# Host-side pre-layout of x and the weights with direct loads, a reordered prologue, and the FFN stage moved one trip later in the pipeline

A Trainium2 kernel in raw Bass for eight cores, reviewed for correctness before it was run.

## The reference

~~~python
import numpy as np
import jax
import jax.numpy as jnp
def _softmax(x, axis=-1):
    return jax.nn.softmax(x, axis=axis)
def _gelu(x):
    return jax.nn.gelu(x, approximate=True)
def _silu(x):
    return jax.nn.silu(x)
def _sigmoid(x):
    return jax.nn.sigmoid(x)
def _layernorm(x, axis=-1, eps=1e-5):
    m = jnp.mean(x, axis=axis, keepdims=True)
    v = jnp.var(x, axis=axis, keepdims=True)
    return (x - m) / jnp.sqrt(v + eps)
def _scatter_add(tgt, idx, src, axis=0):
    return tgt.at[idx].add(src)
def _segment_sum(src, seg, n):
    return jax.ops.segment_sum(src, seg, n)
kernel_name = 'mk_seq_postln_d1_jaxref_1024_7c282a'
def setup_inputs(seed: int = 0):
    np.random.seed(seed)
    _w = jnp.asarray
    def _L0_attn_setup():
        import jax, jax.numpy as jnp
        import numpy as np
        DIM = 1024
        NUM_HEADS = 16
        NUM_KV_HEADS = 2
        HEAD_DIM = DIM // NUM_HEADS
        REPEATS = NUM_HEADS // NUM_KV_HEADS
        WINDOW = 256
        HALF = WINDOW // 2
        BATCH, SEQ = (2, 2048)
        key = jax.random.key(seed)
        ks = jax.random.split(key, 9)
        sc = 1.0 / np.sqrt(DIM)
        return {'x': jax.random.normal(ks[0], (BATCH, SEQ, DIM), jnp.float32), 'Wq': jax.random.normal(ks[1], (DIM, NUM_HEADS * HEAD_DIM), jnp.float32) * sc, 'bq': jax.random.normal(ks[2], (NUM_HEADS * HEAD_DIM,), jnp.float32) * 0.01, 'Wk': jax.random.normal(ks[3], (DIM, NUM_KV_HEADS * HEAD_DIM), jnp.float32) * sc, 'bk': jax.random.normal(ks[4], (NUM_KV_HEADS * HEAD_DIM,), jnp.float32) * 0.01, 'Wv': jax.random.normal(ks[5], (DIM, NUM_KV_HEADS * HEAD_DIM), jnp.float32) * sc, 'bv': jax.random.normal(ks[6], (NUM_KV_HEADS * HEAD_DIM,), jnp.float32) * 0.01, 'Wo': jax.random.normal(ks[7], (DIM, DIM), jnp.float32) * sc, 'bo': jax.random.normal(ks[8], (DIM,), jnp.float32) * 0.01}
    _L0_attn_in = _L0_attn_setup()
    def _L0_ffn_setup():
        import jax, jax.numpy as jnp
        import numpy as np
        OUT_FEATURES = 512
        IN_FEATURES = 512
        def _unfold_tt(G1, G2):
            W = jnp.einsum('abcd,cefg->abefdg', G1, G2)
            return W.reshape(OUT_FEATURES, IN_FEATURES)
        key = jax.random.key(seed)
        ks = jax.random.split(key, 5)
        std = np.sqrt(2.0 / IN_FEATURES).astype(np.float32)
        x = jax.random.normal(ks[0], (8, 4096, 2 * IN_FEATURES), dtype=jnp.float32)
        G1_R = jax.random.uniform(ks[1], (1, 32, 4, 32), jnp.float32, -std, std)
        G2_R = jax.random.uniform(ks[2], (4, 16, 1, 16), jnp.float32, -std, std)
        G1_I = jax.random.uniform(ks[3], (1, 32, 4, 32), jnp.float32, -std, std)
        G2_I = jax.random.uniform(ks[4], (4, 16, 1, 16), jnp.float32, -std, std)
        bias_real = jnp.zeros((OUT_FEATURES,), jnp.float32)
        bias_imag = jnp.zeros((OUT_FEATURES,), jnp.float32)
        return {'x': x, 'G1_R': G1_R, 'G2_R': G2_R, 'G1_I': G1_I, 'G2_I': G2_I, 'bias_real': bias_real, 'bias_imag': bias_imag}
    _L0_ffn_in = _L0_ffn_setup()
    _d = {
        "L0_attn_x": _L0_attn_in["x"],
        "L0_attn_Wq": _L0_attn_in["Wq"],
        "L0_attn_bq": _L0_attn_in["bq"],
        "L0_attn_Wk": _L0_attn_in["Wk"],
        "L0_attn_bk": _L0_attn_in["bk"],
        "L0_attn_Wv": _L0_attn_in["Wv"],
        "L0_attn_bv": _L0_attn_in["bv"],
        "L0_attn_Wo": _L0_attn_in["Wo"],
        "L0_attn_bo": _L0_attn_in["bo"],
        "L0_ffn_G1_R": _L0_ffn_in["G1_R"],
        "L0_ffn_G2_R": _L0_ffn_in["G2_R"],
        "L0_ffn_G1_I": _L0_ffn_in["G1_I"],
        "L0_ffn_G2_I": _L0_ffn_in["G2_I"],
        "L0_ffn_bias_real": _L0_ffn_in["bias_real"],
        "L0_ffn_bias_imag": _L0_ffn_in["bias_imag"],
    }
    _x0 = _d["L0_attn_x"]
    _d["L0_attn_x"] = jax.random.normal(jax.random.fold_in(jax.random.key(seed), 1), (16, 2048, 1024), dtype=_x0.dtype)
    del _x0
    return _d
def reference(L0_attn_x, L0_attn_Wq, L0_attn_bq, L0_attn_Wk, L0_attn_bk, L0_attn_Wv, L0_attn_bv, L0_attn_Wo, L0_attn_bo, L0_ffn_G1_R, L0_ffn_G2_R, L0_ffn_G1_I, L0_ffn_G2_I, L0_ffn_bias_real, L0_ffn_bias_imag):
    def _L0_attn_ref(x, Wq, bq, Wk, bk, Wv, bv, Wo, bo):
        import jax, jax.numpy as jnp
        import numpy as np
        DIM = 1024
        NUM_HEADS = 16
        NUM_KV_HEADS = 2
        HEAD_DIM = DIM // NUM_HEADS
        REPEATS = NUM_HEADS // NUM_KV_HEADS
        WINDOW = 256
        HALF = WINDOW // 2
        BATCH, SEQ = (2, 2048)
        b, s, _ = x.shape
        q = (x @ Wq + bq).reshape(b, s, NUM_HEADS, HEAD_DIM).transpose(0, 2, 1, 3)
        k = (x @ Wk + bk).reshape(b, s, NUM_KV_HEADS, HEAD_DIM).transpose(0, 2, 1, 3)
        v = (x @ Wv + bv).reshape(b, s, NUM_KV_HEADS, HEAD_DIM).transpose(0, 2, 1, 3)
        kp = jnp.pad(k, ((0, 0), (0, 0), (HALF, HALF), (0, 0)))
        vp = jnp.pad(v, ((0, 0), (0, 0), (HALF, HALF), (0, 0)))
        idx = jnp.arange(s)[:, None] + jnp.arange(WINDOW)[None, :]
        k_win = kp[:, :, idx]
        v_win = vp[:, :, idx]
        qg = q.reshape(b, NUM_KV_HEADS, REPEATS, s, HEAD_DIM)
        scores = jnp.einsum('bgrsd,bgswd->bgrsw', qg, k_win)
        probs = jax.nn.softmax(scores, axis=-1)
        out = jnp.einsum('bgrsw,bgswd->bgrsd', probs, v_win)
        out = out.reshape(b, NUM_HEADS, s, HEAD_DIM).transpose(0, 2, 1, 3).reshape(b, s, DIM)
        return out @ Wo + bo
    def _L0_ffn_ref(x, G1_R, G2_R, G1_I, G2_I, bias_real, bias_imag):
        import jax, jax.numpy as jnp
        import numpy as np
        OUT_FEATURES = 512
        IN_FEATURES = 512
        def _unfold_tt(G1, G2):
            W = jnp.einsum('abcd,cefg->abefdg', G1, G2)
            return W.reshape(OUT_FEATURES, IN_FEATURES)
        W_real = _unfold_tt(G1_R, G2_R)
        W_imag = _unfold_tt(G1_I, G2_I)
        x_real, x_imag = jnp.split(x, 2, axis=-1)
        out_real = x_real @ W_real.T - x_imag @ W_imag.T + bias_real
        out_imag = x_real @ W_imag.T + x_imag @ W_real.T + bias_imag
        return jnp.concatenate([out_real, out_imag], axis=-1)
    x = L0_attn_x
    x = _layernorm(x + _L0_attn_ref(x, L0_attn_Wq, L0_attn_bq, L0_attn_Wk, L0_attn_bk, L0_attn_Wv, L0_attn_bv, L0_attn_Wo, L0_attn_bo), axis=-1)
    x = _layernorm(x + _L0_ffn_ref(x, L0_ffn_G1_R, L0_ffn_G2_R, L0_ffn_G1_I, L0_ffn_G2_I, L0_ffn_bias_real, L0_ffn_bias_imag), axis=-1)
    return x
~~~

## The kernel before

This version passed the check below.

~~~python
import numpy as np
import ml_dtypes
import concourse.bass as bass
import concourse.mybir as mybir
from concourse.ap import AP
from concourse.bass_utils import run_bass_kernel_spmd
F32 = mybir.dt.float32
BF16 = mybir.dt.bfloat16
AF = mybir.ActivationFunctionType
ALU = mybir.AluOpType
D = 1024
NT = 32
SEQT = 16
NG = 8
EPS = 1e-5
SHIFT = -32.0
KTW = 18 * 128
VBW = 18 * 130
PAIRS = [(0, 0), (0, 1), (2, 0), (2, 1), (1, 0), (1, 1)]
EXPOS = {0: 0, 2: 2048, 1: 4096}
def build_nc():
    nc = bass.Bass("TRN2", target_bir_lowering=False)
    def dram_in(name, shape, dt=F32):
        return nc.dram_tensor(name, shape, dt, kind="ExternalInput").ap()
    x_d = dram_in("x", [NT * 128, D])
    wq_d = dram_in("wq", [D, D])
    bq_d = dram_in("bq", [128, 8])
    wk_d = dram_in("wk", [D, 128])
    bk_d = dram_in("bk", [128, 1])
    wv_d = dram_in("wv", [D, 128])
    bv_d = dram_in("bv", [128])
    wo_d = dram_in("wo", [D, D])
    bo_d = dram_in("bo", [D])
    g1_d = [dram_in("g1r", [128, 32]), dram_in("g1i", [128, 32])]
    g2_d = [dram_in("g2r", [4, 256]), dram_in("g2i", [4, 256])]
    beta_d = dram_in("beta", [D])
    mask_d = dram_in("mask", [128, 256], BF16)
    dmask_d = dram_in("dmask", [128, 512], BF16)
    y_d = nc.dram_tensor("y", [NT * 128, D], F32, kind="ExternalOutput").ap()
    def sb(name, cols, dt):
        return nc.alloc_sbuf_tensor(name, [128, cols], dt).ap()
    wq_sb = sb("wq_sb", 8192, BF16)
    wo_sb = sb("wo_sb", 8192, BF16)
    wk_sb = sb("wk_sb", 1024, BF16)
    wv_sb = sb("wv_sb", 1024, BF16)
    wrt = sb("wrt", 2048, BF16)
    wit = sb("wit", 2048, BF16)
    witn = sb("witn", 2048, BF16)
    x_bf = sb("x_bf", 4 * D, BF16)
    XT = sb("XT", 2 * 4096, BF16)
    QT = sb("QT", 2 * 4096, BF16)
    KT = sb("KT", 2 * KTW, BF16)
    VB = sb("VB", 2 * VBW, BF16)
    EX = sb("EX", 2 * 6144, BF16)
    attn = sb("attn", 2 * D, BF16)
    attnT = sb("attnT", 2 * D, BF16)
    xr = sb("xr", 4 * D, F32)
    x1 = sb("x1", 2 * D, BF16)
    x1T = sb("x1T", 2 * D, BF16)
    xb = sb("xb", 4 * D, F32)
    Rrec = sb("Rrec", 16, F32)
    st1 = sb("st1", 12, F32)
    st2 = sb("st2", 12, F32)
    mv1 = sb("mv1", 4, F32)
    mv2 = sb("mv2", 4, F32)
    ln1 = sb("ln1", 2, F32)
    ln2 = sb("ln2", 2, F32)
    rs1 = sb("rs1", 2, F32)
    rs2 = sb("rs2", 2, F32)
    bq_sb = sb("bq_sb", 8, F32)
    bk_sb = sb("bk_sb", 1, F32)
    bv_b = sb("bv_b", 128, F32)
    bo_b = sb("bo_b", D, F32)
    beta_b = sb("beta_b", D, F32)
    shift = sb("shift", 1, F32)
    eps = sb("eps", 1, F32)
    mask = sb("mask_s", 256, BF16)
    dmask = sb("dmask_s", 512, BF16)
    g1b = sb("g1b", 64, BF16)
    g2b = sb("g2b", 512, BF16)
    pS = nc.alloc_psum_tensor("pS", [128, 1024], F32).ap()
    pA = nc.alloc_psum_tensor("pA", [128, 1024], F32).ap()
    pW = [nc.alloc_psum_tensor(f"pW{i}", [128, 512], F32).ap() for i in range(4)]
    def ap(base, offset, dims):
        return AP(base.tensor, offset, dims)
    def sem(name):
        return nc.alloc_semaphore(name)
    d_const = sem("d_const")
    d_gates = sem("d_gates")
    d_wkv = sem("d_wkv")
    d_wq = [sem("d_wq0"), sem("d_wq1")]
    d_wo = sem("d_wo")
    d_xbf = [sem(f"d_xbf{i}") for i in range(4)]
    d_xr = [sem(f"d_xr{i}") for i in range(4)]
    d_y = [sem(f"d_y{i}") for i in range(4)]
    d_xt = [sem(f"d_xt{i}") for i in range(8)]
    d_at = [sem(f"d_at{i}") for i in range(2)]
    d_x1t = [sem(f"d_x1t{i}") for i in range(2)]
    pe_w = sem("pe_w")
    pe_s = sem("pe_s")
    pe_a = sem("pe_a")
    act_w = sem("act_w")
    act_e = sem("act_e")
    act_ln = sem("act_ln")
    act_r1 = sem("act_r1")
    act_r2 = sem("act_r2")
    dve_i = sem("dve_i")
    dve_g = sem("dve_g")
    dve_w = sem("dve_w")
    dve_m = sem("dve_m")
    dve_n = sem("dve_n")
    dve_rc = sem("dve_rc")
    dve_st = sem("dve_st")
    dve_v1 = sem("dve_v1")
    dve_v2 = sem("dve_v2")
    dve_x1 = sem("dve_x1")
    dve_o = sem("dve_o")
    gp_i = sem("gp_i")
    gp_r = sem("gp_r")
    gp_b = sem("gp_b")
    wlist = [("G", n) for n in range(8)]
    wlist += [("K", 0), ("V", 0)] + [("Q", n) for n in range(8)]
    for i in range(NT + 2):
        g, j = i // 4, i % 4
        qkv = g + 1 < NG
        if qkv:
            wlist.append(("Q", (g + 1) * 8 + 2 * j))
        if qkv:
            wlist.append(("Q", (g + 1) * 8 + 2 * j + 1))
        if 0 <= i - 2:
            wlist += [("F", 2 * (i - 2)), ("F", 2 * (i - 2) + 1)]
        if 0 <= i - 1 < NT:
            wlist += [("O", 2 * (i - 1)), ("O", 2 * (i - 1) + 1)]
        if qkv:
            if j == 0:
                wlist.append(("K", g + 1))
            wlist.append(("V", (g + 1) * 4 + j))
    wpos = {u: n for n, u in enumerate(wlist)}
    by_act = ("G", "Q", "K")
    wempty = []
    n_act = n_dve = 0
    for u in wlist:
        if u[0] in by_act:
            n_act += 1
            wempty.append((act_w, n_act))
        else:
            n_dve += 1
            wempty.append((dve_w, n_dve))
    def emptied(u):
        return wempty[wpos[u]]
    def vready(t):
        return emptied(("V", 0 if t < 4 else t))
    def bank(u):
        return pW[wpos[u] % 4]
    with nc.Block() as blk:
        @blk.sync
        def _(sp):
            sp.dma_start(mask, mask_d).then_inc(d_const, 16)
            sp.dma_start(dmask, dmask_d).then_inc(d_const, 16)
            sp.dma_start(bq_sb, bq_d).then_inc(d_const, 16)
            sp.dma_start(bk_sb, bk_d).then_inc(d_const, 16)
            sp.dma_start(bv_b, ap(bv_d, 0, [[0, 128], [1, 128]])).then_inc(d_const, 16)
            sp.dma_start(bo_b, ap(bo_d, 0, [[0, 128], [1, D]])).then_inc(d_const, 16)
            sp.dma_start(beta_b, ap(beta_d, 0, [[0, 128], [1, D]])).then_inc(d_const, 16)
            def load_r(t):
                sp.dma_start(xr[:, t % 4 * D:(t % 4 + 1) * D],
                             x_d[t * 128:(t + 1) * 128, :]).then_inc(d_xr[t % 4], 16)
            def xt(t):
                sp.wait_ge(d_xbf[t % 4], (t // 4 + 1) * 16)
                if t >= 8:
                    sp.wait_ge(pe_w, wpos[("V", t - 8 if t >= 12 else 0)] + 1)
                    sp.wait_ge(pe_w, wpos[("Q", (t // 4 - 2) * 8 + 7)] + 1)
                sp.dma_start_transpose(ap(XT, t % 8 * 1024, [[8192, 128], [128, 8], [1, 128]]),
                                       x_bf[:, t % 4 * D:(t % 4 + 1) * D]).then_inc(d_xt[t % 8], 16)
            def attn_t(p):
                sp.wait_ge(dve_n, 2 * p + 2)
                if p >= 2:
                    sp.wait_ge(pe_w, wpos[("O", 2 * (p - 2) + 1)] + 1)
                sp.dma_start_transpose(ap(attnT, p % 2 * D, [[2 * D, 128], [128, 8], [1, 128]]),
                                       attn[:, p % 2 * D:(p % 2 + 1) * D]).then_inc(d_at[p % 2], 16)
            def x1_t(r):
                sp.wait_ge(dve_x1, r + 1)
                if r >= 2:
                    sp.wait_ge(pe_w, wpos[("F", 2 * (r - 2) + 1)] + 1)
                sp.dma_start_transpose(ap(x1T, r % 2 * D, [[2 * D, 128], [128, 8], [1, 128]]),
                                       x1[:, r % 2 * D:(r % 2 + 1) * D]).then_inc(d_x1t[r % 2], 16)
            for t in range(4):
                xt(t)
            for t in range(4):
                load_r(t)
            for t in range(4, 8):
                xt(t)
            for s in range(NT + 2):
                p, r = s - 1, s - 2
                if r >= 0:
                    x1_t(r)
                if 0 <= p < NT:
                    attn_t(p)
                if 0 <= r and r + 4 < NT:
                    load_r(r + 4)
                if s + 8 < NT:
                    xt(s + 8)
                if r >= 0:
                    sp.wait_ge(dve_o, r + 1)
                    sp.dma_start(y_d[r * 128:(r + 1) * 128, :],
                                 xb[:, r % 4 * D:(r % 4 + 1) * D]).then_inc(d_y[r % 4], 16)
            for s in range(4):
                sp.wait_ge(d_y[s], NT // 4 * 16)
        @blk.gpsimd
        def _(gp):
            for m in range(2):
                gp.dma_start(g1b[:, m * 32:(m + 1) * 32], g1_d[m]).then_inc(d_gates, 16)
                gp.dma_start(g2b[:, m * 256:(m + 1) * 256],
                             ap(g2_d[m], 0, [[256, 4], [0, 32], [1, 256]])).then_inc(d_gates, 16)
            def load_x(t):
                gp.dma_start(x_bf[:, t % 4 * D:(t % 4 + 1) * D],
                             x_d[t * 128:(t + 1) * 128, :]).then_inc(d_xbf[t % 4], 16)
            for t in range(4):
                load_x(t)
            gp.dma_start(ap(wk_sb, 0, [[1024, 128], [128, 8], [1, 128]]),
                         ap(wk_d, 0, [[128, 128], [128 * 128, 8], [1, 128]])).then_inc(d_wkv, 16)
            gp.dma_start(ap(wv_sb, 0, [[1024, 128], [128, 8], [1, 128]]),
                         ap(wv_d, 0, [[128, 128], [128 * 128, 8], [1, 128]])).then_inc(d_wkv, 16)
            for h in range(2):
                for c in range(8):
                    gp.dma_start(wq_sb[:, c * 1024 + h * 512:c * 1024 + (h + 1) * 512],
                                 wq_d[c * 128:(c + 1) * 128, h * 512:(h + 1) * 512]).then_inc(d_wq[h], 16)
            gp.memset(KT[:, 0:128], 0.0)
            gp.memset(KT[:, 17 * 128:19 * 128], 0.0)
            gp.memset(KT[:, 35 * 128:36 * 128], 0.0).then_inc(gp_i, 1)
            for t in range(4, 8):
                gp.wait_ge(d_xt[(t - 4) % 8], ((t - 4) // 8 + 1) * 16)
                load_x(t)
            for c in range(8):
                gp.dma_start(wo_sb[:, c * 1024:(c + 1) * 1024], wo_d[c * 128:(c + 1) * 128, :]).then_inc(d_wo, 16)
            for t in range(8, 12):
                gp.wait_ge(d_xt[(t - 4) % 8], ((t - 4) // 8 + 1) * 16)
                load_x(t)
            gp.wait_ge(d_const, 7 * 16)
            for i in range(NT + 2):
                t = i + 11
                if 12 <= t < NT:
                    gp.wait_ge(d_xt[(t - 4) % 8], ((t - 4) // 8 + 1) * 16)
                    load_x(t)
                if i < NT:
                    gp.wait_ge(d_xr[i % 4], (i // 4 + 1) * 16)
                    gp.tensor_tensor(xr[:, i % 4 * D:(i % 4 + 1) * D], xr[:, i % 4 * D:(i % 4 + 1) * D],
                                     bo_b, ALU.add).then_inc(gp_r, 1)
                r = i - 2
                if r >= 0:
                    gp.wait_ge(dve_x1, r + 1)
                    if r >= 4:
                        gp.wait_ge(d_y[r % 4], r // 4 * 16)
                    gp.tensor_tensor(xb[:, r % 4 * D:(r % 4 + 1) * D], x1[:, r % 2 * D:(r % 2 + 1) * D],
                                     beta_b, ALU.add).then_inc(gp_b, 1)
        @blk.tensor
        def _(pe):
            def take_w(u):
                n = wpos[u]
                if n >= 4:
                    pe.wait_ge(*wempty[n - 4])
                return pW[n % 4]
            def gates(n):
                m, dc = n // 4, n % 4
                if dc == 0:
                    pe.wait_ge(dve_g, m + 1)
                p = take_w(("G", n))
                for e in range(16):
                    i = pe.matmul(p[:, e * 32:(e + 1) * 32],
                                  EX[:, e * 512 + dc * 128:e * 512 + (dc + 1) * 128],
                                  g1b[:, m * 32:(m + 1) * 32], start=True, stop=True)
                i.then_inc(pe_w, 1)
            def rhs_x(g, c):
                return ap(XT, g % 2 * 4096 + c * 128, [[8192, 128], [1024, 4], [1, 128]])
            def k_proj(g):
                p = take_w(("K", g))
                for c in range(8):
                    i = pe.matmul(p, wk_sb[:, c * 128:(c + 1) * 128], rhs_x(g, c), start=c == 0, stop=c == 7)
                i.then_inc(pe_w, 1)
            def v_tile(p, col, t):
                for c in range(8):
                    i = pe.matmul(p[:, col:col + 128],
                                  XT[:, t // 4 % 2 * 4096 + t % 4 * 1024 + c * 128:
                                     t // 4 % 2 * 4096 + t % 4 * 1024 + (c + 1) * 128],
                                  wv_sb[:, c * 128:(c + 1) * 128], start=c == 0, stop=c == 7)
                return i
            def q_proj(n):
                g, t = n // 8, n % 8
                p = take_w(("Q", n))
                for c in range(8):
                    i = pe.matmul(p, wq_sb[:, c * 1024 + t * 128:c * 1024 + (t + 1) * 128], rhs_x(g, c),
                                  start=c == 0, stop=c == 7)
                i.then_inc(pe_w, 1)
            def scores(s, k):
                c, pair = PAIRS[k]
                n = 6 * s + k
                if n >= 1:
                    pe.wait_ge(act_e, n)
                b, sl = s // SEQT, s % SEQT
                for gq in range(2):
                    i = pe.matmul(pS[:, gq * 512:(gq + 1) * 512],
                                  KT[64 * gq:64 * gq + 64, b * KTW + (sl + c) * 128:b * KTW + (sl + c + 1) * 128],
                                  ap(QT, 64 * gq * 8192 + s // 4 % 2 * 4096 + pair * 2048 + s % 4 * 128,
                                     [[8192, 64], [512, 4], [1, 128]]),
                                  start=True, stop=True, tile_position=(64 * gq, 0))
                i.then_inc(pe_s, 1)
            def av(p, pair):
                b, sl = p // SEQT, p % SEQT
                if pair == 0:
                    pe.wait_ge(dve_m, 2 * p + 2)
                    pe.wait_ge(act_e, 6 * p + 6)
                    pe.wait_ge(*vready(min(p + 1, b * SEQT + SEQT - 1)))
                if 2 * p + pair >= 1:
                    pe.wait_ge(dve_n, 2 * p + pair)
                for gq in range(2):
                    for c in range(3):
                        for hh in range(4):
                            e0 = p % 2 * 6144 + EXPOS[c] + pair * 1024 + gq * 512 + hh * 128
                            v0 = b * VBW + (sl + c) * 130 + gq * 65
                            i = pe.matmul(pA[:, gq * 512 + hh * 65:gq * 512 + (hh + 1) * 65],
                                          EX[:, e0:e0 + 128], VB[:, v0:v0 + 65],
                                          start=c == 0 and hh == 0, stop=c == 2 and hh == 3)
                i.then_inc(pe_a, 1)
            def ffn(r, half):
                if half == 0:
                    pe.wait_ge(d_x1t[r % 2], (r // 2 + 1) * 16)
                    if r == 0:
                        pe.wait_ge(*emptied(("G", 7)))
                        pe.wait_ge(dve_g, 6)
                p = take_w(("F", 2 * r + half))
                for c in range(8):
                    if half == 0:
                        w = wrt if c < 4 else witn
                    else:
                        w = wit if c < 4 else wrt
                    i = pe.matmul(p, x1T[:, r % 2 * D + c * 128:r % 2 * D + (c + 1) * 128],
                                  w[:, c % 4 * 512:(c % 4 + 1) * 512], start=c == 0, stop=c == 7)
                i.then_inc(pe_w, 1)
            def wo(p, half):
                if half == 0:
                    pe.wait_ge(d_at[p % 2], (p // 2 + 1) * 16)
                    if p == 0:
                        pe.wait_ge(d_wo, 8 * 16)
                ps = take_w(("O", 2 * p + half))
                for c in range(8):
                    i = pe.matmul(ps, attnT[:, p % 2 * D + c * 128:p % 2 * D + (c + 1) * 128],
                                  wo_sb[:, c * 1024 + half * 512:c * 1024 + (half + 1) * 512],
                                  start=c == 0, stop=c == 7)
                i.then_inc(pe_w, 1)
            pe.wait_ge(d_gates, 4 * 16)
            for n in range(8):
                gates(n)
            pe.wait_ge(d_wkv, 2 * 16)
            for t in range(4):
                pe.wait_ge(d_xt[t], 16)
            k_proj(0)
            p = take_w(("V", 0))
            for t in range(4):
                i = v_tile(p, t * 128, t)
            i.then_inc(pe_w, 1)
            for n in range(8):
                if n % 4 == 0:
                    pe.wait_ge(d_wq[n // 4], 8 * 16)
                q_proj(n)
            pe.wait_ge(dve_i, 1)
            pe.wait_ge(gp_i, 1)
            for s in range(NT + 2):
                p, r = s - 1, s - 2
                g, j = s // 4, s % 4
                qkv = g + 1 < NG
                if s < NT:
                    if j == 0:
                        pe.wait_ge(*emptied(("Q", g * 8 + 7)))
                    if s == 0 or j == 3 and s + 1 < NT:
                        pe.wait_ge(*emptied(("K", (s + 1) // 4)))
                    scores(s, 0)
                if 0 <= p < NT:
                    av(p, 0)
                if qkv:
                    if j == 0:
                        for t in range(4 * g + 4, 4 * g + 8):
                            pe.wait_ge(d_xt[t % 8], (t // 8 + 1) * 16)
                    q_proj((g + 1) * 8 + 2 * j)
                if s < NT:
                    scores(s, 1)
                if 0 <= p < NT:
                    av(p, 1)
                if qkv:
                    q_proj((g + 1) * 8 + 2 * j + 1)
                if s < NT:
                    scores(s, 2)
                if r >= 0:
                    ffn(r, 0)
                if s < NT:
                    scores(s, 3)
                if r >= 0:
                    ffn(r, 1)
                if s < NT:
                    scores(s, 4)
                if 0 <= p < NT:
                    wo(p, 0)
                if s < NT:
                    scores(s, 5)
                if 0 <= p < NT:
                    wo(p, 1)
                if qkv:
                    if j == 0:
                        k_proj(g + 1)
                    t = (g + 1) * 4 + j
                    v_tile(take_w(("V", t)), 0, t).then_inc(pe_w, 1)
        @blk.scalar
        def _(act):
            def q_out(n):
                g, t = n // 8, n % 8
                act.wait_ge(pe_w, wpos[("Q", n)] + 1)
                if t == 0 and g >= 2:
                    act.wait_ge(pe_s, 6 * 4 * (g - 1))
                act.activation(QT[:, g % 2 * 4096 + t * 512:g % 2 * 4096 + (t + 1) * 512], bank(("Q", n)),
                               AF.Identity, bias=bq_sb[:, t:t + 1]).then_inc(act_w, 1)
            def k_out(g):
                act.wait_ge(pe_w, wpos[("K", g)] + 1)
                k0 = g // 4 * KTW + (g % 4 * 4 + 1) * 128
                act.activation(KT[:, k0:k0 + 512], bank(("K", g)), AF.Identity, bias=bk_sb).then_inc(act_w, 1)
            def ex(s, k):
                c, pair = PAIRS[k]
                act.wait_ge(pe_s, 6 * s + k + 1)
                if k == 0 and s >= 2:
                    act.wait_ge(pe_a, 2 * (s - 1))
                e0 = s % 2 * 6144 + EXPOS[c] + pair * 1024
                act.activation(EX[:, e0:e0 + 1024], pS, AF.Exp, bias=shift).then_inc(act_e, 1)
            def rstd(r, done, mv, ln, rs, out, n):
                act.wait_ge(done, r + 1)
                act.activation(ln[:, r % 2:r % 2 + 1], mv[:, r % 2 * 2 + 1:r % 2 * 2 + 2], AF.Ln,
                               bias=eps).then_inc(act_ln, 1)
                act.wait_ge(act_ln, n)
                act.activation(rs[:, r % 2:r % 2 + 1], ln[:, r % 2:r % 2 + 1], AF.Exp,
                               scale=-0.5).then_inc(out, 1)
            act.wait_ge(d_const, 7 * 16)
            act.wait_ge(dve_i, 1)
            for n in range(8):
                m, dc = n // 4, n % 4
                act.wait_ge(pe_w, wpos[("G", n)] + 1)
                dst = wrt if m == 0 else wit
                act.activation(ap(dst, dc * 512, [[2048, 128], [16, 32], [1, 16]]),
                               ap(bank(("G", n)), 0, [[512, 128], [1, 32], [32, 16]]),
                               AF.Copy).then_inc(act_w, 1)
            k_out(0)
            for n in range(8):
                q_out(n)
            n_ln = 0
            for s in range(NT + 2):
                p, r = s - 1, s - 2
                g, j = s // 4, s % 4
                qkv = g + 1 < NG
                if r >= 0:
                    n_ln += 1
                    rstd(r, dve_v1, mv1, ln1, rs1, act_r1, n_ln)
                if s < NT:
                    ex(s, 0)
                if qkv:
                    q_out((g + 1) * 8 + 2 * j)
                if s < NT:
                    ex(s, 1)
                if qkv:
                    q_out((g + 1) * 8 + 2 * j + 1)
                if s < NT:
                    ex(s, 2)
                    ex(s, 3)
                    ex(s, 4)
                if r >= 0:
                    n_ln += 1
                    rstd(r, dve_v2, mv2, ln2, rs2, act_r2, n_ln)
                if s < NT:
                    ex(s, 5)
                if qkv and j == 0:
                    k_out(g + 1)
        @blk.vector
        def _(v):
            n_st = 0
            def gate_products(m):
                v.wait_ge(d_gates, 4 * 16)
                v.wait_ge(d_const, 7 * 16)
                if m == 1:
                    v.wait_ge(pe_w, wpos[("G", 3)] + 1)
                v.tensor_tensor(ap(EX, 0, [[2 * 6144, 128], [512, 16], [16, 32], [1, 16]]),
                                ap(g2b, m * 256, [[512, 128], [16, 16], [0, 32], [1, 16]]),
                                ap(dmask, 0, [[512, 128], [0, 16], [16, 32], [1, 16]]),
                                ALU.mult).then_inc(dve_g, 1)
            def v_out(t, n):
                u = ("V", t)
                v.wait_ge(pe_w, wpos[u] + 1)
                v0 = t // SEQT * VBW + (t % SEQT + 1) * 130
                p = bank(u)
                v.tensor_tensor(ap(VB, v0, [[2 * VBW, 128], [130, n], [65, 2], [1, 64]]),
                                ap(p, 0, [[512, 128], [128, n], [64, 2], [1, 64]]),
                                ap(bv_b, 0, [[128, 128], [0, n], [64, 2], [1, 64]]),
                                ALU.add).then_inc(dve_w, 1)
            def masked(s, k):
                v.wait_ge(act_e, 6 * s + 2 * k + 2)
                e = ap(EX, s % 2 * 6144 + 2048 * k, [[2 * 6144, 128], [128, 16], [1, 128]])
                v.tensor_tensor(e, e, ap(mask, k * 128, [[256, 128], [0, 16], [1, 128]]),
                                ALU.mult).then_inc(dve_m, 1)
            def norm(p, pair):
                n = 2 * p + pair + 1
                v.wait_ge(pe_a, n)
                rec = Rrec[:, pair * 8:(pair + 1) * 8]
                v.reciprocal(ap(Rrec, pair * 8, [[16, 128], [4, 2], [1, 4]]),
                             ap(pA, 64, [[1024, 128], [512, 2], [65, 4]])).then_inc(dve_rc, 1)
                v.wait_ge(dve_rc, n)
                if pair == 0 and p >= 2:
                    v.wait_ge(d_at[p % 2], p // 2 * 16)
                v.tensor_tensor(ap(attn, p % 2 * D + pair * 256, [[2 * D, 128], [512, 2], [64, 4], [1, 64]]),
                                ap(pA, 0, [[1024, 128], [512, 2], [65, 4], [1, 64]]),
                                ap(Rrec, pair * 8, [[16, 128], [4, 2], [1, 4], [0, 64]]),
                                ALU.mult).then_inc(dve_n, 1)
            def residual(u, buf, slot, half, ready, n):
                if half == 0:
                    v.wait_ge(ready, n)
                v.wait_ge(pe_w, wpos[u] + 1)
                b0 = slot * D + half * 512
                v.tensor_tensor(buf[:, b0:b0 + 512], bank(u), buf[:, b0:b0 + 512], ALU.add).then_inc(dve_w, 1)
            def stats(u, buf, slot, half, st):
                v.wait_ge(*emptied(u))
                b0 = slot * D + half * 512
                return v.bn_stats(st[:, half * 6:(half + 1) * 6], buf[:, b0:b0 + 512])
            def aggregate(st, mv, r, done):
                v.bn_aggr(mv[:, r % 2 * 2:r % 2 * 2 + 2], st[:, 0:12]).then_inc(done, 1)
            v.memset(shift, SHIFT)
            v.memset(eps, EPS)
            v.memset(VB, 0.0).then_inc(dve_i, 1)
            gate_products(0)
            gate_products(1)
            v.wait_ge(dve_i, 1)
            v.memset(ap(VB, 64, [[2 * VBW, 128], [65, 72]]), 1.0).then_inc(dve_i, 1)
            for dc in range(4):
                v.wait_ge(*emptied(("G", 4 + dc)))
                v.tensor_scalar(witn[:, dc * 512:(dc + 1) * 512], wit[:, dc * 512:(dc + 1) * 512],
                                -1.0, None, ALU.mult).then_inc(dve_g, 1)
            v_out(0, 4)
            for s in range(NT + 2):
                p, r = s - 1, s - 2
                g, j = s // 4, s % 4
                if 0 <= p < NT:
                    norm(p, 0)
                if r >= 0:
                    v.wait_ge(act_r1, r + 1)
                    if r >= 2:
                        v.wait_ge(gp_b, r - 1)
                        v.wait_ge(d_x1t[r % 2], r // 2 * 16)
                    v.tensor_scalar(x1[:, r % 2 * D:(r % 2 + 1) * D], xr[:, r % 4 * D:(r % 4 + 1) * D],
                                    mv1[:, r % 2 * 2:r % 2 * 2 + 1], rs1[:, r % 2:r % 2 + 1],
                                    ALU.subtract, ALU.mult).then_inc(dve_x1, 1)
                if s < NT:
                    masked(s, 0)
                if 0 <= p < NT:
                    norm(p, 1)
                if r >= 0:
                    residual(("F", 2 * r), xb, r % 4, 0, gp_b, r + 1)
                    stats(("F", 2 * r), xb, r % 4, 0, st2)
                if s < NT:
                    masked(s, 1)
                if r >= 0:
                    residual(("F", 2 * r + 1), xb, r % 4, 1, None, 0)
                    stats(("F", 2 * r + 1), xb, r % 4, 1, st2).then_inc(dve_st, 1)
                    n_st += 1
                    v.wait_ge(dve_st, n_st)
                    aggregate(st2, mv2, r, dve_v2)
                if 0 <= p < NT:
                    residual(("O", 2 * p), xr, p % 4, 0, gp_r, p + 1)
                    stats(("O", 2 * p), xr, p % 4, 0, st1)
                if r >= 0:
                    v.wait_ge(act_r2, r + 1)
                    v.tensor_scalar(xb[:, r % 4 * D:(r % 4 + 1) * D], xb[:, r % 4 * D:(r % 4 + 1) * D],
                                    mv2[:, r % 2 * 2:r % 2 * 2 + 1], rs2[:, r % 2:r % 2 + 1],
                                    ALU.subtract, ALU.mult).then_inc(dve_o, 1)
                if 0 <= p < NT:
                    residual(("O", 2 * p + 1), xr, p % 4, 1, None, 0)
                    stats(("O", 2 * p + 1), xr, p % 4, 1, st1).then_inc(dve_st, 1)
                    n_st += 1
                    v.wait_ge(dve_st, n_st)
                    aggregate(st1, mv1, p, dve_v1)
                if g + 1 < NG:
                    v_out((g + 1) * 4 + j, 1)
    return nc
def _consts():
    bf = ml_dtypes.bfloat16
    p = np.arange(128)
    f = np.arange(128)
    left = (p[:, None] >= f[None, :]).astype(np.float32)
    dmask = ((p[:, None] % 32) == (np.arange(512)[None, :] // 16)).astype(np.float32)
    return dict(mask=np.concatenate([left, 1.0 - left], axis=1).astype(bf),
                dmask=dmask.astype(bf))
def _in_maps(L0_attn_x, L0_attn_Wq, L0_attn_bq, L0_attn_Wk, L0_attn_bk,
             L0_attn_Wv, L0_attn_bv, L0_attn_Wo, L0_attn_bo,
             L0_ffn_G1_R, L0_ffn_G2_R, L0_ffn_G1_I, L0_ffn_G2_I,
             L0_ffn_bias_real, L0_ffn_bias_imag):
    def arr(a):
        return np.asarray(a, dtype=np.float32)
    def con(a):
        return np.ascontiguousarray(a)
    x = con(arr(L0_attn_x))
    perm = np.concatenate([np.concatenate([np.arange(64 * t, 64 * t + 64),
                                           np.arange(512 + 64 * t, 512 + 64 * t + 64)])
                           for t in range(8)])
    shared = dict(
        wq=con(arr(L0_attn_Wq)[:, perm]), bq=con(arr(L0_attn_bq)[perm].reshape(8, 128).T),
        wk=con(arr(L0_attn_Wk)), bk=con(arr(L0_attn_bk).reshape(128, 1)),
        wv=con(arr(L0_attn_Wv)), bv=con(arr(L0_attn_bv)),
        wo=con(arr(L0_attn_Wo)), bo=con(arr(L0_attn_bo)),
        g1r=con(arr(L0_ffn_G1_R).reshape(32, 128).T), g1i=con(arr(L0_ffn_G1_I).reshape(32, 128).T),
        g2r=con(arr(L0_ffn_G2_R).reshape(4, 256)), g2i=con(arr(L0_ffn_G2_I).reshape(4, 256)),
        beta=con(np.concatenate([arr(L0_ffn_bias_real), arr(L0_ffn_bias_imag)])),
        **_consts())
    return [dict(x=con(x[2 * c:2 * c + 2].reshape(4096, 1024)), **shared) for c in range(8)]
def kernel(**inputs):
    nc = build_nc()
    in_maps = _in_maps(**inputs)
    res = run_bass_kernel_spmd(nc, in_maps, core_ids=list(range(8)))
    out = np.concatenate([r["y"].reshape(2, 2048, 1024) for r in res.results], axis=0)
    return out
~~~

## The change

The host now supplies a pre-transposed copy of x and partition-major weights, so the on-chip x transposes, the `x_bf` staging buffer and the scattered weight loads disappear. The start-up is reordered so that K and V of the first group run between the two gate halves, with finer DMA semaphores that let each consumer start early. The FFN and second layernorm run three trips behind the scores instead of two, and the gpsimd adds are paced by `dve_m` so that they fall between Vector work. V's buffer is zeroed only in its padding slots.

~~~diff
--- before.py
+++ after.py
@@ -22,15 +22,16 @@
     nc = bass.Bass("TRN2", target_bir_lowering=False)
     def dram_in(name, shape, dt=F32):
         return nc.dram_tensor(name, shape, dt, kind="ExternalInput").ap()
     x_d = dram_in("x", [NT * 128, D])
-    wq_d = dram_in("wq", [D, D])
+    xt_d = dram_in("xt", [NT * 128, D])
+    wq_d = dram_in("wq", [128, 8 * D])
     bq_d = dram_in("bq", [128, 8])
-    wk_d = dram_in("wk", [D, 128])
+    wk_d = dram_in("wk", [128, D])
     bk_d = dram_in("bk", [128, 1])
-    wv_d = dram_in("wv", [D, 128])
+    wv_d = dram_in("wv", [128, D])
     bv_d = dram_in("bv", [128])
-    wo_d = dram_in("wo", [D, D])
+    wo_d = dram_in("wo", [128, 8 * D])
     bo_d = dram_in("bo", [D])
     g1_d = [dram_in("g1r", [128, 32]), dram_in("g1i", [128, 32])]
     g2_d = [dram_in("g2r", [4, 256]), dram_in("g2i", [4, 256])]
     beta_d = dram_in("beta", [D])
@@ -45,9 +46,8 @@
     wv_sb = sb("wv_sb", 1024, BF16)
     wrt = sb("wrt", 2048, BF16)
     wit = sb("wit", 2048, BF16)
     witn = sb("witn", 2048, BF16)
-    x_bf = sb("x_bf", 4 * D, BF16)
     XT = sb("XT", 2 * 4096, BF16)
     QT = sb("QT", 2 * 4096, BF16)
     KT = sb("KT", 2 * KTW, BF16)
     VB = sb("VB", 2 * VBW, BF16)
@@ -84,14 +84,16 @@
     def ap(base, offset, dims):
         return AP(base.tensor, offset, dims)
     def sem(name):
         return nc.alloc_semaphore(name)
+    d_dmask = sem("d_dmask")
     d_const = sem("d_const")
-    d_gates = sem("d_gates")
-    d_wkv = sem("d_wkv")
-    d_wq = [sem("d_wq0"), sem("d_wq1")]
-    d_wo = sem("d_wo")
-    d_xbf = [sem(f"d_xbf{i}") for i in range(4)]
+    d_bias = sem("d_bias")
+    d_gates = [sem("d_gr"), sem("d_gi")]
+    d_wk = sem("d_wk")
+    d_wv = sem("d_wv")
+    d_wq = [sem(f"d_wq{i}") for i in range(8)]
+    d_wo = [sem("d_wo0"), sem("d_wo1")]
     d_xr = [sem(f"d_xr{i}") for i in range(4)]
     d_y = [sem(f"d_y{i}") for i in range(4)]
     d_xt = [sem(f"d_xt{i}") for i in range(8)]
     d_at = [sem(f"d_at{i}") for i in range(2)]
@@ -117,19 +119,19 @@
     dve_o = sem("dve_o")
     gp_i = sem("gp_i")
     gp_r = sem("gp_r")
     gp_b = sem("gp_b")
-    wlist = [("G", n) for n in range(8)]
-    wlist += [("K", 0), ("V", 0)] + [("Q", n) for n in range(8)]
-    for i in range(NT + 2):
+    wlist = [("G", n) for n in range(4)] + [("K", 0), ("V", 0)]
+    wlist += [("G", n) for n in range(4, 8)] + [("Q", n) for n in range(8)]
+    for i in range(NT + 3):
         g, j = i // 4, i % 4
         qkv = g + 1 < NG
         if qkv:
             wlist.append(("Q", (g + 1) * 8 + 2 * j))
         if qkv:
             wlist.append(("Q", (g + 1) * 8 + 2 * j + 1))
-        if 0 <= i - 2:
-            wlist += [("F", 2 * (i - 2)), ("F", 2 * (i - 2) + 1)]
+        if 0 <= i - 3:
+            wlist += [("F", 2 * (i - 3)), ("F", 2 * (i - 3) + 1)]
         if 0 <= i - 1 < NT:
             wlist += [("O", 2 * (i - 1)), ("O", 2 * (i - 1) + 1)]
         if qkv:
             if j == 0:
@@ -154,25 +156,16 @@
         return pW[wpos[u] % 4]
     with nc.Block() as blk:
         @blk.sync
         def _(sp):
+            sp.dma_start(dmask, dmask_d).then_inc(d_dmask, 16)
             sp.dma_start(mask, mask_d).then_inc(d_const, 16)
-            sp.dma_start(dmask, dmask_d).then_inc(d_const, 16)
             sp.dma_start(bq_sb, bq_d).then_inc(d_const, 16)
             sp.dma_start(bk_sb, bk_d).then_inc(d_const, 16)
             sp.dma_start(bv_b, ap(bv_d, 0, [[0, 128], [1, 128]])).then_inc(d_const, 16)
-            sp.dma_start(bo_b, ap(bo_d, 0, [[0, 128], [1, D]])).then_inc(d_const, 16)
-            sp.dma_start(beta_b, ap(beta_d, 0, [[0, 128], [1, D]])).then_inc(d_const, 16)
             def load_r(t):
                 sp.dma_start(xr[:, t % 4 * D:(t % 4 + 1) * D],
                              x_d[t * 128:(t + 1) * 128, :]).then_inc(d_xr[t % 4], 16)
-            def xt(t):
-                sp.wait_ge(d_xbf[t % 4], (t // 4 + 1) * 16)
-                if t >= 8:
-                    sp.wait_ge(pe_w, wpos[("V", t - 8 if t >= 12 else 0)] + 1)
-                    sp.wait_ge(pe_w, wpos[("Q", (t // 4 - 2) * 8 + 7)] + 1)
-                sp.dma_start_transpose(ap(XT, t % 8 * 1024, [[8192, 128], [128, 8], [1, 128]]),
-                                       x_bf[:, t % 4 * D:(t % 4 + 1) * D]).then_inc(d_xt[t % 8], 16)
             def attn_t(p):
                 sp.wait_ge(dve_n, 2 * p + 2)
                 if p >= 2:
                     sp.wait_ge(pe_w, wpos[("O", 2 * (p - 2) + 1)] + 1)
@@ -183,24 +176,24 @@
                 if r >= 2:
                     sp.wait_ge(pe_w, wpos[("F", 2 * (r - 2) + 1)] + 1)
                 sp.dma_start_transpose(ap(x1T, r % 2 * D, [[2 * D, 128], [128, 8], [1, 128]]),
                                        x1[:, r % 2 * D:(r % 2 + 1) * D]).then_inc(d_x1t[r % 2], 16)
-            for t in range(4):
-                xt(t)
-            for t in range(4):
-                load_r(t)
-            for t in range(4, 8):
-                xt(t)
-            for s in range(NT + 2):
-                p, r = s - 1, s - 2
-                if r >= 0:
-                    x1_t(r)
+            sp.wait_ge(d_wq[7], 16)
+            sp.dma_start(bo_b, ap(bo_d, 0, [[0, 128], [1, D]])).then_inc(d_bias, 16)
+            load_r(0)
+            load_r(1)
+            sp.wait_ge(d_wo[1], 2 * 16)
+            sp.dma_start(beta_b, ap(beta_d, 0, [[0, 128], [1, D]])).then_inc(d_bias, 16)
+            load_r(2)
+            load_r(3)
+            for s in range(NT + 3):
+                p, r1, r = s - 1, s - 2, s - 3
+                if 0 <= r1 < NT:
+                    x1_t(r1)
                 if 0 <= p < NT:
                     attn_t(p)
-                if 0 <= r and r + 4 < NT:
-                    load_r(r + 4)
-                if s + 8 < NT:
-                    xt(s + 8)
+                if 0 <= r1 and r1 + 4 < NT:
+                    load_r(r1 + 4)
                 if r >= 0:
                     sp.wait_ge(dve_o, r + 1)
                     sp.dma_start(y_d[r * 128:(r + 1) * 128, :],
                                  xb[:, r % 4 * D:(r % 4 + 1) * D]).then_inc(d_y[r % 4], 16)
@@ -208,52 +201,52 @@
                 sp.wait_ge(d_y[s], NT // 4 * 16)
         @blk.gpsimd
         def _(gp):
             for m in range(2):
-                gp.dma_start(g1b[:, m * 32:(m + 1) * 32], g1_d[m]).then_inc(d_gates, 16)
+                gp.dma_start(g1b[:, m * 32:(m + 1) * 32], g1_d[m]).then_inc(d_gates[m], 16)
                 gp.dma_start(g2b[:, m * 256:(m + 1) * 256],
-                             ap(g2_d[m], 0, [[256, 4], [0, 32], [1, 256]])).then_inc(d_gates, 16)
+                             ap(g2_d[m], 0, [[256, 4], [0, 32], [1, 256]])).then_inc(d_gates[m], 16)
             def load_x(t):
-                gp.dma_start(x_bf[:, t % 4 * D:(t % 4 + 1) * D],
-                             x_d[t * 128:(t + 1) * 128, :]).then_inc(d_xbf[t % 4], 16)
+                gp.dma_start(XT[:, t % 8 * 1024:(t % 8 + 1) * 1024],
+                             xt_d[t * 128:(t + 1) * 128, :]).then_inc(d_xt[t % 8], 16)
+            gp.dma_start(wk_sb, wk_d).then_inc(d_wk, 16)
             for t in range(4):
                 load_x(t)
-            gp.dma_start(ap(wk_sb, 0, [[1024, 128], [128, 8], [1, 128]]),
-                         ap(wk_d, 0, [[128, 128], [128 * 128, 8], [1, 128]])).then_inc(d_wkv, 16)
-            gp.dma_start(ap(wv_sb, 0, [[1024, 128], [128, 8], [1, 128]]),
-                         ap(wv_d, 0, [[128, 128], [128 * 128, 8], [1, 128]])).then_inc(d_wkv, 16)
-            for h in range(2):
-                for c in range(8):
-                    gp.dma_start(wq_sb[:, c * 1024 + h * 512:c * 1024 + (h + 1) * 512],
-                                 wq_d[c * 128:(c + 1) * 128, h * 512:(h + 1) * 512]).then_inc(d_wq[h], 16)
+            gp.dma_start(wv_sb, wv_d).then_inc(d_wv, 16)
+            for t in range(8):
+                gp.dma_start(wq_sb[:, t * 1024:(t + 1) * 1024],
+                             wq_d[:, t * 1024:(t + 1) * 1024]).then_inc(d_wq[t], 16)
             gp.memset(KT[:, 0:128], 0.0)
             gp.memset(KT[:, 17 * 128:19 * 128], 0.0)
             gp.memset(KT[:, 35 * 128:36 * 128], 0.0).then_inc(gp_i, 1)
             for t in range(4, 8):
-                gp.wait_ge(d_xt[(t - 4) % 8], ((t - 4) // 8 + 1) * 16)
                 load_x(t)
-            for c in range(8):
-                gp.dma_start(wo_sb[:, c * 1024:(c + 1) * 1024], wo_d[c * 128:(c + 1) * 128, :]).then_inc(d_wo, 16)
-            for t in range(8, 12):
-                gp.wait_ge(d_xt[(t - 4) % 8], ((t - 4) // 8 + 1) * 16)
-                load_x(t)
-            gp.wait_ge(d_const, 7 * 16)
-            for i in range(NT + 2):
-                t = i + 11
-                if 12 <= t < NT:
-                    gp.wait_ge(d_xt[(t - 4) % 8], ((t - 4) // 8 + 1) * 16)
+            for h in range(2):
+                for q in range(2):
+                    o = h * 4096 + q * 2048
+                    gp.dma_start(wo_sb[:, o:o + 2048], wo_d[:, o:o + 2048]).then_inc(d_wo[h], 16)
+            for i in range(NT + 3):
+                t = i + 8
+                if t < NT:
+                    gp.wait_ge(pe_w, wpos[("V", t - 8 if t >= 12 else 0)] + 1)
+                    gp.wait_ge(pe_w, wpos[("Q", (t // 4 - 2) * 8 + 7)] + 1)
                     load_x(t)
+                r1 = i - 2
+                if 0 <= r1 < NT:
+                    gp.wait_ge(dve_x1, r1 + 1)
+                    if i < NT:
+                        gp.wait_ge(dve_m, 2 * i + 1)
+                    if r1 >= 4:
+                        gp.wait_ge(d_y[r1 % 4], r1 // 4 * 16)
+                    gp.tensor_tensor(xb[:, r1 % 4 * D:(r1 % 4 + 1) * D], x1[:, r1 % 2 * D:(r1 % 2 + 1) * D],
+                                     beta_b, ALU.add).then_inc(gp_b, 1)
                 if i < NT:
+                    if i == 0:
+                        gp.wait_ge(d_bias, 2 * 16)
                     gp.wait_ge(d_xr[i % 4], (i // 4 + 1) * 16)
+                    gp.wait_ge(dve_m, 2 * i + 2)
                     gp.tensor_tensor(xr[:, i % 4 * D:(i % 4 + 1) * D], xr[:, i % 4 * D:(i % 4 + 1) * D],
                                      bo_b, ALU.add).then_inc(gp_r, 1)
-                r = i - 2
-                if r >= 0:
-                    gp.wait_ge(dve_x1, r + 1)
-                    if r >= 4:
-                        gp.wait_ge(d_y[r % 4], r // 4 * 16)
-                    gp.tensor_tensor(xb[:, r % 4 * D:(r % 4 + 1) * D], x1[:, r % 2 * D:(r % 2 + 1) * D],
-                                     beta_b, ALU.add).then_inc(gp_b, 1)
         @blk.tensor
         def _(pe):
             def take_w(u):
                 n = wpos[u]
@@ -262,8 +255,9 @@
                 return pW[n % 4]
             def gates(n):
                 m, dc = n // 4, n % 4
                 if dc == 0:
+                    pe.wait_ge(d_gates[m], 2 * 16)
                     pe.wait_ge(dve_g, m + 1)
                 p = take_w(("G", n))
                 for e in range(16):
                     i = pe.matmul(p[:, e * 32:(e + 1) * 32],
@@ -287,9 +281,9 @@
             def q_proj(n):
                 g, t = n // 8, n % 8
                 p = take_w(("Q", n))
                 for c in range(8):
-                    i = pe.matmul(p, wq_sb[:, c * 1024 + t * 128:c * 1024 + (t + 1) * 128], rhs_x(g, c),
+                    i = pe.matmul(p, wq_sb[:, t * 1024 + c * 128:t * 1024 + (c + 1) * 128], rhs_x(g, c),
                                   start=c == 0, stop=c == 7)
                 i.then_inc(pe_w, 1)
             def scores(s, k):
                 c, pair = PAIRS[k]
@@ -338,35 +332,36 @@
                 i.then_inc(pe_w, 1)
             def wo(p, half):
                 if half == 0:
                     pe.wait_ge(d_at[p % 2], (p // 2 + 1) * 16)
-                    if p == 0:
-                        pe.wait_ge(d_wo, 8 * 16)
+                if p == 0:
+                    pe.wait_ge(d_wo[half], 2 * 16)
                 ps = take_w(("O", 2 * p + half))
                 for c in range(8):
                     i = pe.matmul(ps, attnT[:, p % 2 * D + c * 128:p % 2 * D + (c + 1) * 128],
-                                  wo_sb[:, c * 1024 + half * 512:c * 1024 + (half + 1) * 512],
+                                  wo_sb[:, half * 4096 + c * 512:half * 4096 + (c + 1) * 512],
                                   start=c == 0, stop=c == 7)
                 i.then_inc(pe_w, 1)
-            pe.wait_ge(d_gates, 4 * 16)
-            for n in range(8):
+            for n in range(4):
                 gates(n)
-            pe.wait_ge(d_wkv, 2 * 16)
+            pe.wait_ge(d_wk, 16)
             for t in range(4):
                 pe.wait_ge(d_xt[t], 16)
             k_proj(0)
+            pe.wait_ge(d_wv, 16)
             p = take_w(("V", 0))
             for t in range(4):
                 i = v_tile(p, t * 128, t)
             i.then_inc(pe_w, 1)
+            for n in range(4, 8):
+                gates(n)
             for n in range(8):
-                if n % 4 == 0:
-                    pe.wait_ge(d_wq[n // 4], 8 * 16)
+                pe.wait_ge(d_wq[n], 16)
                 q_proj(n)
             pe.wait_ge(dve_i, 1)
             pe.wait_ge(gp_i, 1)
-            for s in range(NT + 2):
-                p, r = s - 1, s - 2
+            for s in range(NT + 3):
+                p, r = s - 1, s - 3
                 g, j = s // 4, s % 4
                 qkv = g + 1 < NG
                 if s < NT:
                     if j == 0:
@@ -434,30 +429,34 @@
                                bias=eps).then_inc(act_ln, 1)
                 act.wait_ge(act_ln, n)
                 act.activation(rs[:, r % 2:r % 2 + 1], ln[:, r % 2:r % 2 + 1], AF.Exp,
                                scale=-0.5).then_inc(out, 1)
-            act.wait_ge(d_const, 7 * 16)
-            act.wait_ge(dve_i, 1)
-            for n in range(8):
+            def gate_out(n):
                 m, dc = n // 4, n % 4
                 act.wait_ge(pe_w, wpos[("G", n)] + 1)
                 dst = wrt if m == 0 else wit
                 act.activation(ap(dst, dc * 512, [[2048, 128], [16, 32], [1, 16]]),
                                ap(bank(("G", n)), 0, [[512, 128], [1, 32], [32, 16]]),
                                AF.Copy).then_inc(act_w, 1)
+            for n in range(4):
+                gate_out(n)
+            act.wait_ge(d_const, 4 * 16)
             k_out(0)
+            for n in range(4, 8):
+                gate_out(n)
             for n in range(8):
                 q_out(n)
+            act.wait_ge(dve_i, 1)
             n_ln = 0
-            for s in range(NT + 2):
-                p, r = s - 1, s - 2
+            for s in range(NT + 3):
+                r1, r = s - 2, s - 3
                 g, j = s // 4, s % 4
                 qkv = g + 1 < NG
-                if r >= 0:
+                if s < NT:
+                    ex(s, 0)
+                if 0 <= r1 < NT:
                     n_ln += 1
-                    rstd(r, dve_v1, mv1, ln1, rs1, act_r1, n_ln)
-                if s < NT:
-                    ex(s, 0)
+                    rstd(r1, dve_v1, mv1, ln1, rs1, act_r1, n_ln)
                 if qkv:
                     q_out((g + 1) * 8 + 2 * j)
                 if s < NT:
                     ex(s, 1)
@@ -466,21 +465,20 @@
                 if s < NT:
                     ex(s, 2)
                     ex(s, 3)
                     ex(s, 4)
+                    ex(s, 5)
                 if r >= 0:
                     n_ln += 1
                     rstd(r, dve_v2, mv2, ln2, rs2, act_r2, n_ln)
-                if s < NT:
-                    ex(s, 5)
                 if qkv and j == 0:
                     k_out(g + 1)
         @blk.vector
         def _(v):
             n_st = 0
             def gate_products(m):
-                v.wait_ge(d_gates, 4 * 16)
-                v.wait_ge(d_const, 7 * 16)
+                v.wait_ge(d_gates[m], 2 * 16)
+                v.wait_ge(d_dmask, 16)
                 if m == 1:
                     v.wait_ge(pe_w, wpos[("G", 3)] + 1)
                 v.tensor_tensor(ap(EX, 0, [[2 * 6144, 128], [512, 16], [16, 32], [1, 16]]),
                                 ap(g2b, m * 256, [[512, 128], [16, 16], [0, 32], [1, 16]]),
@@ -526,35 +524,36 @@
             def aggregate(st, mv, r, done):
                 v.bn_aggr(mv[:, r % 2 * 2:r % 2 * 2 + 2], st[:, 0:12]).then_inc(done, 1)
             v.memset(shift, SHIFT)
             v.memset(eps, EPS)
-            v.memset(VB, 0.0).then_inc(dve_i, 1)
+            for b0, n in ((0, 2), (17 * 130, 4), (35 * 130, 2)):
+                v.memset(ap(VB, b0, [[2 * VBW, 128], [65, n], [1, 64]]), 0.0)
+            v.memset(ap(VB, 64, [[2 * VBW, 128], [65, 72]]), 1.0).then_inc(dve_i, 1)
             gate_products(0)
             gate_products(1)
-            v.wait_ge(dve_i, 1)
-            v.memset(ap(VB, 64, [[2 * VBW, 128], [65, 72]]), 1.0).then_inc(dve_i, 1)
+            v.wait_ge(d_const, 4 * 16)
+            v_out(0, 4)
             for dc in range(4):
                 v.wait_ge(*emptied(("G", 4 + dc)))
                 v.tensor_scalar(witn[:, dc * 512:(dc + 1) * 512], wit[:, dc * 512:(dc + 1) * 512],
                                 -1.0, None, ALU.mult).then_inc(dve_g, 1)
-            v_out(0, 4)
-            for s in range(NT + 2):
-                p, r = s - 1, s - 2
+            for s in range(NT + 3):
+                p, r1, r = s - 1, s - 2, s - 3
                 g, j = s // 4, s % 4
                 if 0 <= p < NT:
                     norm(p, 0)
-                if r >= 0:
-                    v.wait_ge(act_r1, r + 1)
-                    if r >= 2:
-                        v.wait_ge(gp_b, r - 1)
-                        v.wait_ge(d_x1t[r % 2], r // 2 * 16)
-                    v.tensor_scalar(x1[:, r % 2 * D:(r % 2 + 1) * D], xr[:, r % 4 * D:(r % 4 + 1) * D],
-                                    mv1[:, r % 2 * 2:r % 2 * 2 + 1], rs1[:, r % 2:r % 2 + 1],
+                if 0 <= r1 < NT:
+                    v.wait_ge(act_r1, r1 + 1)
+                    if r1 >= 2:
+                        v.wait_ge(gp_b, r1 - 1)
+                        v.wait_ge(d_x1t[r1 % 2], r1 // 2 * 16)
+                    v.tensor_scalar(x1[:, r1 % 2 * D:(r1 % 2 + 1) * D], xr[:, r1 % 4 * D:(r1 % 4 + 1) * D],
+                                    mv1[:, r1 % 2 * 2:r1 % 2 * 2 + 1], rs1[:, r1 % 2:r1 % 2 + 1],
                                     ALU.subtract, ALU.mult).then_inc(dve_x1, 1)
+                if 0 <= p < NT:
+                    norm(p, 1)
                 if s < NT:
                     masked(s, 0)
-                if 0 <= p < NT:
-                    norm(p, 1)
                 if r >= 0:
                     residual(("F", 2 * r), xb, r % 4, 0, gp_b, r + 1)
                     stats(("F", 2 * r), xb, r % 4, 0, st2)
                 if s < NT:
@@ -598,21 +597,25 @@
         return np.asarray(a, dtype=np.float32)
     def con(a):
         return np.ascontiguousarray(a)
     x = con(arr(L0_attn_x))
+    def by_part(w):
+        return w.reshape(8, 128, w.shape[1]).transpose(1, 0, 2)
     perm = np.concatenate([np.concatenate([np.arange(64 * t, 64 * t + 64),
                                            np.arange(512 + 64 * t, 512 + 64 * t + 64)])
                            for t in range(8)])
     shared = dict(
-        wq=con(arr(L0_attn_Wq)[:, perm]), bq=con(arr(L0_attn_bq)[perm].reshape(8, 128).T),
-        wk=con(arr(L0_attn_Wk)), bk=con(arr(L0_attn_bk).reshape(128, 1)),
-        wv=con(arr(L0_attn_Wv)), bv=con(arr(L0_attn_bv)),
-        wo=con(arr(L0_attn_Wo)), bo=con(arr(L0_attn_bo)),
+        wq=con(by_part(arr(L0_attn_Wq)[:, perm]).reshape(128, 8, 8, 128).transpose(0, 2, 1, 3).reshape(128, 8192)),
+        bq=con(arr(L0_attn_bq)[perm].reshape(8, 128).T),
+        wk=con(by_part(arr(L0_attn_Wk)).reshape(128, 1024)), bk=con(arr(L0_attn_bk).reshape(128, 1)),
+        wv=con(by_part(arr(L0_attn_Wv)).reshape(128, 1024)), bv=con(arr(L0_attn_bv)),
+        wo=con(by_part(arr(L0_attn_Wo)).reshape(128, 8, 2, 512).transpose(0, 2, 1, 3).reshape(128, 8192)), bo=con(arr(L0_attn_bo)),
         g1r=con(arr(L0_ffn_G1_R).reshape(32, 128).T), g1i=con(arr(L0_ffn_G1_I).reshape(32, 128).T),
         g2r=con(arr(L0_ffn_G2_R).reshape(4, 256)), g2i=con(arr(L0_ffn_G2_I).reshape(4, 256)),
         beta=con(np.concatenate([arr(L0_ffn_bias_real), arr(L0_ffn_bias_imag)])),
         **_consts())
-    return [dict(x=con(x[2 * c:2 * c + 2].reshape(4096, 1024)), **shared) for c in range(8)]
+    xt = x.reshape(8, NT, 128, 8, 128).transpose(0, 1, 4, 3, 2).reshape(8, NT * 128, D)
+    return [dict(x=con(x[2 * c:2 * c + 2].reshape(4096, 1024)), xt=con(xt[c]), **shared) for c in range(8)]
 def kernel(**inputs):
     nc = build_nc()
     in_maps = _in_maps(**inputs)
     res = run_bass_kernel_spmd(nc, in_maps, core_ids=list(range(8)))
~~~

## The check

The check is the build for the chip, then a run in the instruction-level simulator with its race detector on. The run must end, and the outputs must be finite and agree with the reference within bounds. The ways it can end:

A. it passes
B. a data race: two accesses to the same memory (SBUF, PSUM or DRAM) that nothing orders, a PSUM bank conflict among them
C. a semaphore race: a wait that different increments can meet, or an increment or clear that is not ordered with a wait and can change what the wait sees
D. deadlock or hang: instructions wait on each other for ever, whether the build finds the cycle, the simulator stops, or the run times out
E. NaN or inf turns up in an output or on the way
F. wrong values: finite, but they differ from the reference by more than the check allows
G. a read of memory that was never written or still holds another tile's data, or an access out of bounds
H. the build refuses the kernel: no space, an operand or instruction that the hardware rules do not allow, or a check of the builder such as low-precision accumulation
I. the chip stops the program with an error

## The review, before the run

**Work-bank order.** `wlist` must match the order of PE and of both evacuators.
- The prologue on PE is G0-3, K0, V0, G4-7, Q0-7, as in the list. ACT runs G0-3, K0, G4-7, Q0-7, and DVE starts with V0.
- In the loop PE emits Q, Q, F, F, O, O, (K), V. The F index uses `i - 3` in the list and `r = s - 3` on PE and DVE.
- `emptied` and `bank` derive from the list, so the counts agree.

**Start-up waits.** G6 (position 8) needs K0 evacuated, and G7 (position 9) needs V0 evacuated (`dve_w` 1). DVE reaches `v_out(0, 4)` after `gate_products(1)`, which needs only `pe_w` 4, so nothing is circular. SP waits on `d_wq[7]` and `d_wo[1]`, which gpsimd issues without depending on SP.

**DMA counts.** `d_const` has 4 DMAs against `4 * 16`. `d_bias`, each `d_gates[m]` and each `d_wo[h]` have 2 against `2 * 16`. Every such wait is for the full total. `mask` and `bv_b` are covered on DVE by the wait before `v_out(0, 4)`, `bk_sb` and `bq_sb` on ACT before `k_out(0)`, and `bo_b` and `beta_b` by the `d_bias` wait at i = 0.

**XT reuse.** `load_x(t)` for t >= 8 overwrites tile t-8 after waiting for `("V", t-8)` and `("Q", (t//4-2)*8+7)`. For t = 31 that is V23 and Q47, the last users in group 5; that group's K precedes Q47. At s = 4, PE needs tiles 8-11. The last is issued at gpsimd i = 3, after adds that need only DVE's s = 2, so there is no cycle.

**VB.** Zeros cover slots 0, 17, 18 and 35 in 64-column runs. The ones cover 64 + 65k for k < 72, and 72 * 65 = 4680 is the whole row. `v_out` fills slots 1-16 and 19-34. The three sets are disjoint and complete, so dropping the middle `dve_i` wait is sound. The only `dve_i` increment sits on the last memset, so it also covers `shift`, `eps` and the zeros. ACT now waits for it just before its loop, ahead of the first use.

**EX.** `ex(0, 0)` follows `gate_out(7)`, which waits for G7, so the gate products have been read.

**x1, x1T, xb, xr under the new lag.** This area deserves the least trust.
- x1: DVE writes r1 after `gp_b >= r1-1` and `d_x1t >= r1//2*16`, so both readers of r1-2 are done.
- x1T: `x1_t(r1)` waits for F of r1-2, which is at PE trip r1+1, before SP trip r1+2.
- xb: the gpsimd add waits for `d_y` of r1-4, and DVE's residual waits for `gp_b >= r+1`, produced at gpsimd trip s-1.
- xr: `load_r(r1 + 4)` follows `x1_t(r1)`, hence `dve_x1 >= r1+1`, the last read of that slot.
- mv1 and rs1: `rstd(r+2)` needs `dve_v1 >= r+3`, which DVE reaches after reading slot r.

**Loop cycles.** The final scaling on DVE at s waits for `act_r2`, now after `ex(s, 5)`. That needs `scores(s, 5)`, behind `wo(p, 0)` on PE, which needs `attn_t(p)` and hence `norm(p, 1)`, earlier on DVE. O0's bank needs this trip's Q0 evacuated, which ACT has done. SP issues `attn_t(p)` before the y wait. Gpsimd's `dve_m >= 2*i+1` and `2*i+2` are met in DVE trip i; that trip needs only `gp_b` index i-3 and `gp_r` i. The tail closes: x1 stops at r1 = 31, F and y run to s = 34, and each `d_y` reaches 128.

**Layouts.** `xt` is (tile, feature within chunk, chunk, token), matching `rhs_x` and `v_tile`. `wq` is (p, t, c, col), read at `t * 1024 + c * 128`. `wo` is (p, half, c, col), read at `half * 4096 + c * 512`. `wk` and `wv` are (p, c, col). All agree.

**Hardware rules and numerics.** Casting loads remain on gpsimd, which the Trainium skill's DMA page requires for a cast. All remaining transposes are on SP alone, so there is one transposing stream. SBUF use falls. The arithmetic and precision are unchanged.

Chances: A 92%, B 3%, C 1%, D 2%, E 0.3%, F 1%, G 0.3%, H 0.3%, I 0.1%.

Forecast: A

## The result

The version passed the check. It also gave the right result on a Trainium2 chip.

## Why

The reordered start-up holds because PE, ACT and DVE follow one shared order. In `wlist`, G0-3 take positions 0-3, K0 is 4, V0 is 5, G4-7 are 6-9 and Q0-7 are 10-17. `take_w` makes position n wait for n-4, so G6 waits for K0 and G7 waits for V0.

ACT runs `gate_out` 0-3, `k_out(0)`, then `gate_out` 4-7, so `act_w` 5 really means K0 has left its bank. Had ACT kept all eight gate units ahead of `k_out(0)`, its fifth increment would come from G4. G6 could then overwrite K0's unread bank (not run).

On DVE, `v_out(0, 4)` now stands ahead of the `witn` loop. That loop waits for `emptied(("G", 4 + dc))`, which at dc = 3 is G7. In PE's order, `gates(7)` waits for `dve_w` 1, which `v_out(0, 4)` gives. In the earlier DVE order, with the loop first, DVE would wait at dc = 3 for G7, PE would wait for V0's evacuation, and V0's evacuation would stand behind that loop (not run).

Loads now go straight into `XT`, with no staging buffer between. Slot reuse is guarded by both `wpos[("V", t - 8 if t >= 12 else 0)] + 1` and `wpos[("Q", (t // 4 - 2) * 8 + 7)] + 1`. For t = 8, at gpsimd trip 0, these are V0 and Q7, both in the prologue. Without the Q wait, that load could overwrite a tile that Q0-7 still read (not run). For t = 12 they are V4, at PE trip 0, and Q15, at PE trip 3. For t = 15, V7 comes after Q15 in trip 3, so there the V wait asks for the higher count. From gpsimd trip 1 on, the `dve_m` wait of the trip before orders the load as well: ahead of trip 4, `dve_m` 8 has needed `act_e` 22, which ACT gives after `q_out(15)`. Both units lie in the prologue or in a PE trip before the gpsimd trip that waits, and that PE trip needs only earlier gpsimd trips, so these waits close no cycle.

The longer lag fits the existing buffers.
- `xb` has four slots. Gpsimd fills r1 at its trip r1+2, DVE uses it at r1+3, and the refill waits for `d_y` of r1-4.
- `x1` is rewritten only after `gp_b` reaches r1-1 and `d_x1t` reaches r1//2*16, which covers both readers of r1-2.
- `x1_t(r1)` waits for F of r1-2, which is at PE trip r1+1. PE reads the result at r1+3.
- `load_r(r1 + 4)` stands after `x1_t(r1)` on SP, so `dve_x1` has passed the last read of that `xr` slot.

`rstd` for the second layernorm now follows `ex(s, 5)`. DVE's last scaling waits for it, and it needs `scores(s, 5)`. On PE that stands after `wo(p, 0)`, which needs the Q bank that ACT emptied earlier in the trip, or, with no Q left, the previous trip's O bank. It also needs `attn_t(p)`, hence `norm(p, 1)`, which precedes the scaling in DVE's order.

In `VB`, the zero runs, the ones at 64 + 65k and the `v_out` runs are disjoint and together cover the row, so the narrower memset leaves nothing unwritten. The single `dve_i` increment sits on the last of six memsets. Its use as a signal for the earlier five rests on Vector's in-order completion, as in the version before.

The layouts agree by index: `xt` is (tile, feature, chunk, token), `wq` is (p, t, c, col) and `wo` is (p, half, c, col).

The evidence is one simulator pass and one right chip result. It does not show which waits are needed or how much slack each has, and no timing is shown.

## On a chip

A simulator pass does not show real DMA and engine timing. Two transposing DMA streams in flight at once are a fault that the chip does not report: the Trainium skill's DMA page says they can corrupt both outputs silently. The code keeps the remaining transposes on SP alone, and the chip result was right. That result does not by itself exclude a rare timing-dependent order.

## The review in hindsight

The forecast was right. The step that decided it was checking that `wlist` gives the order in which PE, ACT and DVE take the banks, then working out positions: G6 behind K0 and G7 behind V0, with `gate_products(1)`, which stands ahead of `v_out(0, 4)`, needing only `pe_w` 4 from PE. The walk through the new lag for `x1`, `x1T`, `xb` and `xr` closed the other risky area with a quoted wait or a trip number for each.

Two things were thinner than they should be. The review called the start-up not circular without naming the `witn` loop, whose wait for G7 is the reason `v_out(0, 4)` had to move ahead of it. It also said that the `dve_i` increment on the last memset "also covers `shift`, `eps` and the zeros" without saying that this rests on Vector instructions completing in order. Neither changes the outcome.

## What to carry to other kernels

When work units share banks through a position list, any reorder must be made in the list, in the producer and in every evacuator it touches together. Then, with four banks, for each new position n, find which engine empties n-4 and check that nothing earlier in that engine's code waits, directly or through another engine, for position n or a later one. When a stage moves a trip later or a staging buffer goes away, recount for each buffer the trip of the last read and the trip of the next write, and check that the reuse wait, or another order that can be named, covers every reader. Here the `XT` waits name V and the last Q of the group, and that group's K precedes that Q on PE.
